# A change to a kernel

A Trainium2 kernel in raw Bass. Each change is traced through the code before it is run; then its result is given, and at the end why.

## The inputs

From the reference program:

~~~python
kernel_name = 'mk_adaln_d1_jaxref_r4_24379b'
_drawn_inputs = setup_inputs
def setup_inputs(seed: int=0):
    np.random.seed(seed)
    _w = jnp.asarray
    def _L0_attn_setup():
        import jax, jax.numpy as jnp
        import numpy as np
        H = 1024
        D = H // 4
        key = jax.random.key(seed)
        k1, k2, k3, k4, k5 = jax.random.split(key, 5)
        x = jax.random.normal(k1, (4, 1024, H), dtype=jnp.float32)
        s_in = 1.0 / np.sqrt(H)
        Wqkv = jax.random.normal(k2, (H, 3 * D), dtype=jnp.float32) * s_in
        bqkv = jax.random.normal(k3, (3 * D,), dtype=jnp.float32) * 0.01
        Wo = jax.random.normal(k4, (D, H), dtype=jnp.float32) * (1.0 / np.sqrt(D))
        bo = jax.random.normal(k5, (H,), dtype=jnp.float32) * 0.01
        return {'x': x, 'Wqkv': Wqkv, 'bqkv': bqkv, 'Wo': Wo, 'bo': bo}
    _L0_attn_in = _L0_attn_setup()
    def _L0_ffn_setup():
        import jax, jax.numpy as jnp
        import numpy as np
        LORA_RANK = 16
        LORA_ALPHA = 16
        LORA_SCALE = LORA_ALPHA / LORA_RANK
        key = jax.random.key(seed)
        k1, k2, k3, k4, k5 = jax.random.split(key, 5)
        B, S, D_IN, D_OUT, N_LORA, R = (8, 512, 1024, 1024, 3, LORA_RANK)
        std = 1.0 / np.sqrt(D_IN)
        x = jax.random.normal(k1, (B, S, D_IN), dtype=jnp.float32)
        weight = jax.random.truncated_normal(k2, -3.0, 3.0, (D_OUT, D_IN), dtype=jnp.float32) * std
        bias = jax.random.normal(k3, (D_OUT,), dtype=jnp.float32) * 0.01
        lora_A = jax.random.normal(k4, (N_LORA, R, D_IN), dtype=jnp.float32) * std
        lora_B = jax.random.normal(k5, (N_LORA, D_OUT, R), dtype=jnp.float32) * 0.02
        lora_start_indices = jnp.arange(4, dtype=jnp.int64) * 2
        return {'x': x, 'weight': weight, 'bias': bias, 'lora_A': lora_A, 'lora_B': lora_B, 'lora_start_indices': lora_start_indices}
    _L0_ffn_in = _L0_ffn_setup()
    _L0_c = _w((lambda *s: np.random.randn(*s).astype(np.float32) * 0.05)(4, 1024))
    _L0_wmod = _w((lambda *s: np.random.randn(*s).astype(np.float32) * 0.05)(1024, 6 * 1024) * 1024 ** (-0.5))
    _d = {'L0_attn_x': _L0_attn_in['x'], 'L0_attn_Wqkv': _L0_attn_in['Wqkv'], 'L0_attn_bqkv': _L0_attn_in['bqkv'], 'L0_attn_Wo': _L0_attn_in['Wo'], 'L0_attn_bo': _L0_attn_in['bo'], 'L0_ffn_weight': _L0_ffn_in['weight'], 'L0_ffn_bias': _L0_ffn_in['bias'], 'L0_ffn_lora_A': _L0_ffn_in['lora_A'], 'L0_ffn_lora_B': _L0_ffn_in['lora_B'], 'L0_ffn_lora_start_indices': _L0_ffn_in['lora_start_indices'], 'L0_c': _L0_c, 'L0_wmod': _L0_wmod}
    _x0 = _d['L0_attn_x']
    _d['L0_attn_x'] = jax.random.normal(jax.random.fold_in(jax.random.key(seed), 1), (4, 1024, 1024), dtype=_x0.dtype)
    del _x0
    return _d
def setup_inputs(seed=0):
    import zlib
    import numpy as np
    out = dict(_drawn_inputs(seed))
    spreads = {}
    factors = {'L0_attn_Wqkv': 3.772,
     'L0_attn_bqkv': 8.0,
     'L0_attn_Wo': 3.732,
     'L0_attn_bo': 64.0,
     'L0_ffn_bias': 64.0,
     'L0_ffn_lora_A': 4.094,
     'L0_ffn_lora_B': 4.12}
    for name, (base, spread) in spreads.items():
        noise = np.random.default_rng([zlib.crc32(name.encode()), seed]).standard_normal(out[name].shape)
        drawn = base * np.exp(spread * noise) if base else spread * noise
        out[name] = jnp.asarray(drawn.astype(out[name].dtype))
    for name, factor in factors.items():
        out[name] = (out[name] * factor).astype(out[name].dtype)
    return out
~~~

## The kernel

This version passes the check below. Parts that the changes do not touch are left out, as marked.

~~~python
from contextlib import ExitStack
import numpy as np
import concourse.bass as bass
from concourse import mybir
F32 = mybir.dt.float32
F32R = mybir.dt.float32r
I32 = mybir.dt.int32
ALU = mybir.AluOpType
ACT = mybir.ActivationFunctionType
AX_X = mybir.AxisListType.X
P = 128
B, S, H = 4, 1024, 1024
D = H // 4
CT = H // P
DT = D // P
BANK = 512
CHUNK = 512
QT = S // P
MODS = 6
SA, CA, GA, SB, CB, GB = range(MODS)
NL, RANK = 3, 16
LO_ROW = 64
WM = 7
EPS = 1e-5
SCALE = float(D) ** -0.5
LAST = B - 1
# ... lines 27 to 42 left out
    return {"ident": np.eye(P, dtype=np.float32), "sel": sel, "pick": pick, "which": which}
FIRST = [
    ("turn_c", (), "A", None), ("mod", (0, CA, 0), "D", None), ("mod", (0, CA, 1), "D", None),
    ("turn_lora", (), "B", None), ("stats", (0, 0)), ("mod_turn", (0, CA), "D", ("mod", (0, CA), 0)),
    ("mod", (1, SA, 0), "D", ("mod_turn", (0, CA), 0)), ("mod", (1, SA, 1), "D", None),
    ("mod_turn", (1, SA), "D", ("mod", (1, SA), 0)), ("norm", (0, 0)), ("w_split", (0,)),
    ("T", (0, 0, 0), "A", ("turn_c", (), 0)), ("T", (0, 0, 1), "B", ("turn_lora", (), 0)),
    ("stats", (0, 1)), ("w_split", (1,)), ("norm", (0, 1)), ("T", (0, 1, 0), "A", ("T", (0, 0, 0), 0)),
    ("T", (0, 1, 1), "C", None), ("w_split", (2,)), ("stats", (1, 0)), ("w_split", (3,)),
    ("mod", (2, GA, 0), "D", ("mod_turn", (1, SA), 0)), ("norm", (1, 0)),
    ("Q", (0, 0), "B", ("T", (0, 0, 1), 0)), ("mod", (2, GA, 1), "D", None),
    ("T", (1, 0, 0), "A", ("T", (0, 1, 0), 0)), ("Q", (0, 1), "B", None),
    ("T", (1, 0, 1), "C", ("T", (0, 1, 1), 0)), ("stats", (1, 1)),
    ("mod_turn", (2, GA), "D", ("mod", (2, GA), 0)), ("K", (0, 0), "A", ("T", (1, 0, 0), 0)),
    ("norm", (1, 1)), ("mod", (3, SB, 0), "D", ("mod_turn", (2, GA), 0)), ("K", (0, 1), "A", None),
    ("T", (1, 1, 0), "B", ("Q", (0,), 0)), ("mod", (3, SB, 1), "D", None),
    ("V", (0, 0), "C", ("T", (1, 0, 1), 0)), ("T", (1, 1, 1), "B", ("T", (1, 1, 0), 0)),
    ("mod_turn", (3, SB), "D", ("mod", (3, SB), 0)), ("V", (0, 1), "C", None),
    ("mod", (4, CB, 0), "D", ("mod_turn", (3, SB), 0)), ("Q", (1, 0), "B", ("T", (1, 1, 1), 0)),
    ("mod", (4, CB, 1), "D", None), ("Q", (1, 1), "B", None),
    ("mod_turn", (4, CB), "D", ("mod", (4, CB), 0)), ("mod", (5, GB, 0), "D", ("mod_turn", (4, CB), 0)),
    ("K", (1, 0), "A", ("K", (0,), 0)), ("mod", (5, GB, 1), "D", None), ("K", (1, 1), "A", None),
    ("mod_turn", (5, GB), "D", ("mod", (5, GB), 0)), ("V", (1, 0), "C", ("V", (0,), 0)),
    ("turn_wo", (), "D", ("mod_turn", (5, GB), 0)), ("gates", ()), ("gate", (), "D", ("turn_wo", (), 0)),
    ("V", (1, 1), "C", None), ("wo_lo", ()), ("row", (), "D", ("gate", (), 0)),
]
ATTENTION = [
    ("load_x", (0, 0)), ("S", (0,), "A", ("K", (1,), -1)), ("S", (1,), "B", ("Q", (1,), -1)),
    ("stats", (0, 0)), ("radd", (0,)), ("radd", (1,)), ("PT", (0,), "C", ("V", (1,), -1)),
    ("S", (2,), "A", ("S", (0,), 0)), ("norm", (0, 0)), ("PT", (1,), "D", ("row", (), -1)),
    ("S", (3,), "B", ("S", (1,), 0)), ("T", (0, 0, 0), "C", ("PT", (0,), 0)),
    ("PT", (2,), "D", ("PT", (1,), 0)), ("load_x", (0, 1)), ("S", (4,), "A", ("S", (2,), 0)),
    ("T", (0, 0, 1), "C", ("T", (0, 0, 0), 0)), ("stats", (0, 1)), ("PT", (3,), "D", ("PT", (2,), 0)),
    ("S", (5,), "B", ("S", (3,), 0)), ("PV", (0, 0), "C", ("T", (0, 0, 1), 0)), ("norm", (0, 1)),
    ("load_x", (1, 0)), ("PT", (4,), "D", ("PT", (3,), 0)), ("S", (6,), "A", ("S", (4,), 0)),
    ("PV", (0, 1), "C", None), ("PT", (5,), "D", ("PT", (4,), 0)), ("T", (0, 1, 0), "B", ("S", (5,), 0)),
    ("S", (7,), "B", ("T", (0, 1, 0), 0)), ("PT", (6,), "D", ("PT", (5,), 0)),
    ("O", (0,), "A", ("S", (6,), 0)), ("store", (0,)), ("load_r", (2,)),
    ("T", (0, 1, 1), "C", ("PV", (0,), 0)), ("stats", (1, 0)), ("O", (1,), "D", ("PT", (6,), 0)),
    ("store", (1,)), ("load_r", (3,)), ("norm", (1, 0)), ("K", (0, 0), "A", ("O", (0,), 0)), ("radd", (2,)),
    ("PT", (7,), "C", ("T", (0, 1, 1), 0)), ("radd", (3,)), ("K", (0, 1), "A", None),
    ("O", (2,), "D", ("O", (1,), 0)), ("store", (2,)), ("load_r", (4,)), ("O", (3,), "B", ("S", (7,), 0)),
    ("store", (3,)), ("load_r", (5,)), ("PV", (1, 0), "C", ("PT", (7,), 0)), ("radd", (4,)), ("radd", (5,)),
    ("T", (1, 0, 0), "D", ("O", (2,), 0)), ("PV", (1, 1), "C", None), ("O", (4,), "B", ("O", (3,), 0)),
    ("store", (4,)), ("load_r", (6,)), ("Q", (0, 0), "A", ("K", (0,), 0)),
    ("T", (1, 0, 1), "D", ("T", (1, 0, 0), 0)), ("load_x", (1, 1)), ("stats", (1, 1)),
    ("O", (5,), "C", ("PV", (1,), 0)), ("store", (5,)), ("load_r", (7,)), ("Q", (0, 1), "A", None),
    ("norm", (1, 1)), ("radd", (6,)), ("radd", (7,)), ("O", (6,), "B", ("O", (4,), 0)),
    ("T", (1, 1, 0), "D", ("T", (1, 0, 1), 0)), ("V", (0, 0), "A", ("Q", (0,), 0)), ("store", (6,)),
    ("O", (7,), "C", ("O", (5,), 0)), ("store", (7,)), ("load_wo", ()), ("load_next", (0,)),
    ("load_next", (1,)), ("T", (1, 1, 1), "D", ("T", (1, 1, 0), 0)), ("V", (0, 1), "A", None),
    ("gates", ()), ("Q", (1, 0), "B", ("O", (6,), 0)), ("gate", (), "D", ("T", (1, 1, 1), 0)),
    ("Q", (1, 1), "B", None), ("wo_lo", ()), ("K", (1, 0), "A", ("V", (0,), 0)), ("K", (1, 1), "A", None),
    ("row", (), "D", ("gate", (), 0)), ("V", (1, 0), "C", ("O", (7,), 0)), ("V", (1, 1), "C", None),
]
LAST_ATTENTION = [
    ("load_x", (0, 0)), ("load_stack", ()), ("load_rows", (0,)), ("load_rows", (1,)),
    ("S", (0,), "A", ("K", (1,), -1)), ("S", (1,), "B", ("Q", (1,), -1)), ("stats", (0, 0)), ("radd", (0,)),
    ("radd", (1,)), ("PT", (0,), "C", ("V", (1,), -1)), ("S", (2,), "A", ("S", (0,), 0)), ("norm", (0, 0)),
    ("PT", (1,), "D", ("row", (), -1)), ("S", (3,), "B", ("S", (1,), 0)),
    ("T", (0, 0, 0), "C", ("PT", (0,), 0)), ("PT", (2,), "D", ("PT", (1,), 0)), ("load_x", (0, 1)),
    ("S", (4,), "A", ("S", (2,), 0)), ("T", (0, 0, 1), "C", ("T", (0, 0, 0), 0)), ("stats", (0, 1)),
    ("PT", (3,), "D", ("PT", (2,), 0)), ("S", (5,), "B", ("S", (3,), 0)),
    ("PV", (0, 0), "C", ("T", (0, 0, 1), 0)), ("norm", (0, 1)), ("load_x", (1, 0)),
    ("PT", (4,), "D", ("PT", (3,), 0)), ("S", (6,), "A", ("S", (4,), 0)), ("PV", (0, 1), "C", None),
    ("PT", (5,), "D", ("PT", (4,), 0)), ("T", (0, 1, 0), "B", ("S", (5,), 0)),
    ("S", (7,), "B", ("T", (0, 1, 0), 0)), ("PT", (6,), "D", ("PT", (5,), 0)),
    ("O", (0,), "A", ("S", (6,), 0)), ("store", (0,)), ("load_r", (2,)),
    ("T", (0, 1, 1), "C", ("PV", (0,), 0)), ("stats", (1, 0)), ("O", (1,), "D", ("PT", (6,), 0)),
    ("store", (1,)), ("load_r", (3,)), ("norm", (1, 0)), ("PT", (7,), "C", ("T", (0, 1, 1), 0)),
    ("load_rows", (2,)), ("turn_w", (0,), "A", ("O", (0,), 0)), ("load_rows", (3,)),
    ("turn_w", (1,), "B", ("S", (7,), 0)), ("store_w2t", (0,)), ("radd", (2,)),
    ("O", (2,), "D", ("O", (1,), 0)), ("store", (2,)), ("load_r", (4,)), ("store_w2t", (1,)),
    ("load_rows", (4,)), ("turn_w", (2,), "A", ("turn_w", (0,), 0)), ("picks", ()), ("load_rows", (5,)),
    ("turn_w", (3,), "B", ("turn_w", (1,), 0)), ("store_w2t", (2,)), ("radd", (3,)),
    ("O", (3,), "C", ("PT", (7,), 0)), ("store", (3,)), ("load_r", (5,)),
    ("PV", (1, 0), "A", ("turn_w", (2,), 0)), ("radd", (4,)), ("PV", (1, 1), "A", None),
    ("store_w2t", (3,)), ("pick_a", (), "B", ("turn_w", (3,), 0)), ("turn_w", (4,), "D", ("O", (2,), 0)),
    ("load_rows", (6,)), ("O", (4,), "C", ("O", (3,), 0)), ("store", (4,)), ("load_r", (6,)),
    ("pick_b", (), "B", ("pick_a", (), 0)), ("turn_w", (5,), "D", ("turn_w", (4,), 0)), ("load_rows", (7,)),
    ("store_w2t", (4,)), ("store_w2t", (5,)), ("radd", (5,)), ("T", (1, 0, 0), "A", ("PV", (1,), 0)),
    ("O", (5,), "C", ("O", (4,), 0)), ("store", (5,)), ("load_r", (7,)),
    ("turn_w", (6,), "B", ("pick_b", (), 0)), ("T", (1, 0, 1), "D", ("turn_w", (5,), 0)), ("stats", (1, 1)),
    ("turn_w", (7,), "A", ("T", (1, 0, 0), 0)), ("radd", (6,)), ("store_w2t", (6,)), ("store_w2t", (7,)),
    ("load_x", (1, 1)), ("load_w2t", (0,)), ("load_w2t", (1,)), ("O", (6,), "C", ("O", (5,), 0)),
    ("store", (6,)), ("norm", (1, 1)), ("gates2", ()), ("gate2", (), "B", ("turn_w", (6,), 0)),
    ("T", (1, 1, 0), "A", ("turn_w", (7,), 0)), ("row2", (), "B", ("gate2", (), 0)),
    ("W", (0,), "D", ("T", (1, 0, 1), 0)), ("load_w2t", (2,)), ("W_lo", (0,)),
    ("W", (1,), "D", ("W", (0,), 0)), ("load_w2t", (3,)), ("W_lo", (1,)), ("radd", (7,)),
    ("T", (1, 1, 1), "C", ("O", (6,), 0)), ("W", (2,), "D", ("W", (1,), 0)), ("load_w2t", (4,)),
    ("O", (7,), "B", ("row2", (), 0)), ("store", (7,)), ("W_lo", (2,)), ("W", (3,), "D", ("W", (2,), 0)),
    ("load_w2t", (5,)), ("W_lo", (3,)),
]
ENTER_SECOND = [
    ("load_res", (0, 0, 0)), ("load_res", (0, 0, 1)), ("load_res", (0, 1, 0)), ("load_res", (0, 1, 1)),
    ("load_w2t", (6,)), ("load_w2t", (7,)), ("radd2", (0, 0, 0)),
    ("F", (0, 0, 0, 0), "A", ("T", (1, 1, 0), LAST)), ("W", (4,), "D", ("W", (3,), LAST)), ("W_lo", (4,)),
    ("F", (0, 0, 0, 1), "A", None), ("W", (5,), "D", ("W", (4,), 0)), ("W_lo", (5,)),
    ("F", (0, 0, 0, 2), "A", None), ("W", (6,), "D", ("W", (5,), 0)), ("W_lo", (6,)),
    ("F", (0, 0, 0, 3), "A", None), ("y_store", (0, 0, 0)), ("radd2", (0, 0, 1)),
# ... lines 143 to 150 left out
SECOND = [
# ... lines 152 to 186 left out
END = [
# ... lines 188 to 197 left out
OF_SECOND = ("picks", "pick_a", "pick_b", "gates2", "gate2", "row2", "turn_w", "W", "W_lo", "F",
             "radd2", "y_store", "load_rows", "store_w2t", "load_w2t", "load_res", "load_stack")
def build_block(nc, x, wqkv, bqkv, wo, bo, w2, bias, lora_a, lora_b, starts, c, wmod,
                k_ident, k_sel, k_pick, k_which, y):
    with ExitStack() as ctx:
        def sb(name, shape, dt=F32, at=ctx):
            return at.enter_context(nc.sbuf_tensor(name, shape, dt))
        def sem(name):
            return ctx.enter_context(nc.semaphore(name))
        x1_dram = nc.dram_tensor("x1_dram", [B * S, H], F32, kind="Internal").ap()
        w2t_dram = nc.dram_tensor("w2t_dram", [2 * CT // 2, P, 2 * BANK], F32, kind="Internal").ap()
        lora_dram = nc.dram_tensor("lora_dram", [2, P, H], F32, kind="Internal").ap()
        pair = {n: ctx.enter_context(nc.psum_tensor(f"pair{n}", [P, 2 * BANK], F32)) for n in "ABCD"}
# ... lines 211 to 234 left out
            a_both = sb("a_both", [P, H], F32R, at=early)
            b_raw = sb("b_raw", [P, CT, P], at=early)
            b_both = sb("b_both", [P, H], F32R, at=early)
# ... lines 238 to 259 left out
            wo_lo = sb("wo_lo", [P, DT, H], F32R, at=first)
# ... lines 261 to 277 left out
        pick_b = sb("pick_b", [P, 2, P], F32R)
# ... lines 279 to 296 left out
        st_lora = sem("st_lora")
# ... lines 298 to 312 left out
        lora_lo = sem("lora_lo")
# ... lines 314 to 329 left out
        h_lo_made = sem("h_lo_made")
        q_done, k_done, v_done = sem("q_done"), sem("k_done"), sem("v_done")
        q_hi_made, k_hi_made, v_hi_made = sem("q_hi_made"), sem("k_hi_made"), sem("v_hi_made")
        q_lo_made, k_lo_made, v_lo_made = sem("q_lo_made"), sem("k_lo_made"), sem("v_lo_made")
# ... lines 334 to 371 left out
        def round_no(stage, b, j, r):
            return 4 * (b + 1) + 2 * j + r + stage * 2 * 2 * B
        def turn_no(stage, b, j, r, half):
            return 2 * round_no(stage, b, j, r) + half
        def f_no(b, j, h, p):
            return QT * (b if j else b + 1) + 4 * j + 2 * h + p
        def wait(eng, s, value):
            if not isinstance(value, int) or value > 0:
                eng.wait_ge(s, value)
        def wait_emptied(eng, before, b, prep):
# ... lines 382 to 391 left out
            s, value = {
# ... lines 393 to 397 left out
                "T": lambda: (h_affine, 4 * turn_no(stage, b, *i) + 4),
                "Q": lambda: (q_lo_made, 2 * (2 * (b + 1) + i[0]) + 2),
                "K": lambda: (k_lo_made, 2 * (2 * (b + 1) + i[0]) + 2),
                "V": lambda: (v_lo_made, 2 * (2 * (b + 1) + i[0]) + 2),
                "gate": lambda: (wo_gated, DT * (b + 1) + DT),
                "row": lambda: (row_made, b + 2),
                "S": lambda: (exp_made, QT * b + i[0] + 1),
# ... lines 405 to 416 left out
        def h_parts(j, r, ct):
            where = (slice(None), slice(ct, ct + 2), slice(2 * r * P, 2 * (r + 1) * P))
            return (xs[:, :, ct * P:(ct + 2) * P].rearrange("p k (c n) -> p c k n", c=2),
                    h_hi[j][where].rearrange("p c (k n) -> p c k n", k=2),
                    h_lo[j][where].rearrange("p c (k n) -> p c k n", k=2))
        block = ctx.enter_context(nc.Block())
        @block.sync
        def _(sp):
            def load_xs(stage, b, j, r):
                wait(sp, h_lo_made, 2 * turn_no(stage, b, j, r, 0))
                src = x if stage == 0 else x1_dram
                if stage == 1:
                    for i in range(2):
                        wait(sp, st_x1[i], 16 * QT // 2 * (b + 2))
                for i in range(2):
                    row = (b + 1) * S + j * CHUNK + (2 * r + i) * P
                    sp.dma_start(xs[:, i, :], src[bass.ds(row, P), :]).then_inc(ld_xs[i], 16)
            def load_wm(n, q):
                slot, k = n % WM, n % CT
                wait(sp, mod_used, n - WM + 1)
                sp.dma_start(wm[:, slot, :], wmod[k * P:(k + 1) * P, q * H:(q + 1) * H]).then_inc(ld_wm[slot], 16)
            def load_residual(b, t):
                wait(sp, st_x1[t % 2], 16 * (QT // 2 * b + t // 2))
                sp.dma_start(xr[:, t % 2, :], x[bass.ds(b * S + t * P, P), :]).then_inc(ld_xr[t % 2], 16)
            def load_wo(b):
                wait(sp, pt_done, QT * (b + 1))
                sp.dma_start(probs[:, :, :], wo.rearrange("(d p) n -> p d n", p=P)).then_inc(ld_wo, 16)
            def load_rows(n):
                h, cp = n // 4, n % 4
                if n < 2:
                    sp.wait_ge(v_done, 4 * B)
                wait(sp, w2_turned, n - 1)
                src = w2[h * BANK:(h + 1) * BANK, cp * 2 * P:(cp + 1) * 2 * P]
                sp.dma_start(w2_rows[:, n % 2, :].rearrange("p (o c) -> p o c", o=4),
                             src.rearrange("(o p) c -> p o c", p=P)).then_inc(ld_rows[n % 2], 16)
            def store_w2t(n):
                sp.wait_ge(w2t_made, n + 1)
                sp.dma_start(w2t_dram[n], w2t[:, n % 2, :]).then_inc(st_w2t[n % 2], 16)
            def load_stack():
                sp.wait_ge(v_done, 4 * B)
                sp.dma_start(pick[:, :, :], k_pick.rearrange("s p n -> p s n")).then_inc(ld_stack, 16)
                sp.dma_start(a_stack[:, :].bitcast(F32), lora_dram[0]).then_inc(ld_stack, 16)
                sp.dma_start(b_stack[:, :].bitcast(F32), lora_dram[1]).then_inc(ld_stack, 16)
            def load_w2t(b, n):
                wait(sp, w_sum_made, 8 * (b + 1) + n - 1)
                sp.wait_ge(st_w2t[n % 2], 16 * 4)
                sp.dma_start(w2t[:, n % 2, :], w2t_dram[n]).then_inc(ld_w2t[n % 2], 16)
            def load_res(b, j, h, p):
                slot = 2 * h + p
                batch = b if j else b + 1
                if j == 0 and isinstance(b, int) and b < 0:
                    sp.wait_ge(o_done, QT * B)
                    for i in range(2):
                        sp.wait_ge(st_x1[i], 16 * QT // 2 * B)
                else:
                    sp.wait_ge(st_y[slot], 16 * (2 * batch + j))
                row = batch * S + j * CHUNK + p * 2 * P
                src = x1_dram[bass.ds(row, 2 * P), h * BANK:(h + 1) * BANK].rearrange("(t p) n -> p t n", p=P)
                sp.dma_start(res[:, slot, :].rearrange("p (t n) -> p t n", t=2), src).then_inc(ld_res[slot], 16)
            def step(entry, b, prep):
                what, i = entry[0], entry[1]
                if what in OF_SECOND:
                    b = prep[1]
                if what == "load_x":
                    load_xs(*prep, *i)
                elif what == "load_r":
                    load_residual(b, *i)
                elif what == "load_next":
                    load_residual(b + 1, *i)
                elif what == "load_wo":
                    load_wo(b)
                elif what == "load_rows":
                    load_rows(*i)
                elif what == "store_w2t":
                    store_w2t(*i)
                elif what == "load_stack":
                    load_stack()
                elif what == "load_w2t":
                    load_w2t(b, *i)
                elif what == "load_res":
                    load_res(b, *i)
# ... lines 498 to 535 left out
        def _(pool):
            nc.gpsimd.memset(power[:, :], -0.5).then_inc(g_step, 1)
            nc.gpsimd.memset(eps[:, :], EPS).then_inc(g_step, 1)
            pool.wait_ge(zeroed, 3)
            for at in (0, LO_ROW):
                pool.dma_start(a_raw[at:at + NL * RANK, :], lora_a.rearrange("n r d -> (n r) d")).then_inc(ld_lora, 16)
                for n in range(NL):
                    pool.dma_start(b_raw[:, :, at + n * RANK:at + (n + 1) * RANK],
                                   lora_b[n].rearrange("(t p) r -> p t r", p=P)).then_inc(ld_lora, 16)
            pool.dma_start(start_i[:, :], starts.partition_broadcast(P)).then_inc(ld_lora, 16)
            pool.dma_start(which[:, :], k_which).then_inc(ld_lora, 16)
            pool.dma_start(bqkvT[:, :], bqkv.rearrange("(f p) -> p f", p=P),
                               allow_slow_non_contiguous=True).then_inc(ld_lora, 16)
            pool.dma_start(boT[:, :], bo.rearrange("(f p) -> p f", p=P),
                               allow_slow_non_contiguous=True).then_inc(ld_lora, 16)
            pool.dma_start(biasT[:, :], bias.rearrange("(f p) -> p f", p=P),
                               allow_slow_non_contiguous=True).then_inc(ld_lora, 16)
            pool.wait_ge(lora_lo, 2)
            pool.dma_start(lora_dram[0], a_both[:, :].bitcast(F32)).then_inc(st_lora, 16)
            pool.dma_start(lora_dram[1], b_both[:, :].bitcast(F32)).then_inc(st_lora, 16)
            def step(entry, b, stage, prep):
                what, i = entry[0], entry[1]
                if what in OF_SECOND:
                    b = prep[1]
                if what == "stats":
                    n = round_no(*prep, *i)
                    pool.wait_ge(mv_made, 2 * n + 2)
                    nc.gpsimd.tensor_tensor(rstd[:, 0, :], mv[:, :, 1], eps[:, :], ALU.add).then_inc(var_eps, 1)
                    pool.wait_ge(var_eps, n + 1)
                    nc.gpsimd.tensor_tensor(rstd[:, 1, :], rstd[:, 0, :], power[:, :], ALU.pow).then_inc(rstd_made, 1)
                elif what == "radd":
                    t = i[0]
                    pool.wait_ge(ld_xr[t % 2], 16 * (QT // 2 * b + t // 2 + 1))
                    pool.wait_ge(row_made, b + 1)
                    xt = xr[:, t % 2, :]
                    nc.gpsimd.tensor_tensor(xt, xt, row_bc[:, :], ALU.add).then_inc(residual_made, 1)
                elif what == "store":
                    t = i[0]
                    pool.wait_ge(x1_made, QT * b + t + 1)
                    pool.dma_start(x1_dram[bass.ds(b * S + t * P, P), :], xr[:, t % 2, :]).then_inc(st_x1[t % 2], 16)
                elif what == "radd2":
                    j, h, p = i
                    n = f_no(b, j, h, p)
                    slot, batch = 2 * h + p, (b if j else b + 1)
                    pool.wait_ge(ld_res[slot], 16 * (2 * batch + j + 1))
                    pool.wait_ge(row2_made, batch + 1)
                    rt = res[:, slot, :].rearrange("p (t n) -> p t n", t=2)
                    row = row2_bc[:, h * BANK:(h + 1) * BANK].unsqueeze(1).to_broadcast([P, 2, BANK])
                    nc.gpsimd.tensor_tensor(rt, rt, row, ALU.add).then_inc(residual2_made, 1)
                elif what == "y_store":
                    j, h, p = i
                    n = f_no(b, j, h, p)
                    slot, batch = 2 * h + p, (b if j else b + 1)
                    pool.wait_ge(y_made, n + 1)
                    dst = y[bass.ds(batch * S + j * CHUNK + p * 2 * P, 2 * P), h * BANK:(h + 1) * BANK]
                    pool.dma_start(dst.rearrange("(t p) n -> p t n", p=P),
                                   res[:, slot, :].rearrange("p (t n) -> p t n", t=2)).then_inc(st_y[slot], 16)
            pool.wait_ge(g_step, 2)
            for entry in FIRST:
                step(entry, -1, 0, (0, -1))
# ... lines 596 to 607 left out
            for slot in range(4):
                pool.wait_ge(st_y[slot], 16 * 2 * B)
            pool.wait_ge(st_lora, 32)
        @block.scalar
        def _(act):
            def emptied_copy(dst, src, made):
                nc.scalar.activation(dst, src, ACT.Copy).then_inc(made, 1)
            def step(entry, b, stage, prep):
# ... lines 616 to 619 left out
                if what == "turn_lora":
                    act.wait_ge(ld_lora, 16 * 13)
                    nc.scalar.activation(a_both[:, :], a_raw[:, :], ACT.Copy).then_inc(lora_hi, 1)
                    act.wait_ge(lora_turned, 1)
                    nc.scalar.activation(b_both[:, :], ps[:, :], ACT.Copy).then_inc(lora_hi, 1)
                elif what == "mod":
                    if i[2] == 0:
# ... lines 627 to 636 left out
                elif what == "T":
# ... lines 638 to 640 left out
                    if stage == 0 and entry in FIRST and i == (1, 0, 0):
                        act.wait_ge(st_lora, 32)
                    if stage == 0 and i == (1, 0, 0) and not (isinstance(b, int) and b < 0):
                        act.wait_ge(pv_done, 4 * (b + 1))
# ... lines 645 to 662 left out
                                         ACT.Identity, bias=bqkvT[:, col + m:col + m + 1]).then_inc(made, 1)
                elif what == "V":
                    p = i[1]
                    act.wait_ge(v_done, 2 * (2 * (b + 1) + i[0]) + p + 1)
                    emptied_copy(v_hi[:, 4 * i[0] + 2 * p:4 * i[0] + 2 * p + 2, :],
                                 ps[:, p * BANK:(p + 1) * BANK].rearrange("p (t n) -> p t n", t=2), v_hi_made)
                elif what == "gate":
# ... lines 670 to 728 left out
            def n_slot(i):
                return i[0] % 2
# ... lines 731 to 743 left out
        def _(dve):
            chain = [0]
            def link(ins):
                chain[0] += 1
                ins.then_inc(v_step, 1)
                dve.wait_ge(v_step, chain[0])
            def step(entry, b, stage, prep):
# ... lines 751 to 820 left out
                elif what == "norm":
                    n = round_no(*prep, *i)
                    if i == (0, 0):
                        pst, pb = prep
                        wait(dve, h_affine, 4 * turn_no(pst, pb, 0, 0, 0))
                        if stage == 0 and isinstance(b, int) and b < 0:
                            dve.wait_ge(mod_made, 2)
# ... lines 828 to 834 left out
                elif what == "T":
                    j, r, half = i
                    n = turn_no(*prep, *i)
                    for sub in range(2):
                        h, hi, lo = h_parts(j, r, 4 * half + 2 * sub)
                        dve.wait_ge(h_hi_made, 2 * n + sub + 1)
                        nc.vector.tensor_tensor(lo, h, hi.bitcast(F32), ALU.subtract).then_inc(h_lo_made, 1)
                elif what in ("Q", "K"):
                    n = 2 * (b + 1) + i[0]
# ... lines 844 to 850 left out
                                                   ALU.add, ALU.subtract).then_inc(made, 1)
                elif what == "V":
                    p = i[1]
                    dve.wait_ge(v_hi_made, 2 * (2 * (b + 1) + i[0]) + p + 1)
                    where = (slice(None), slice(4 * i[0] + 2 * p, 4 * i[0] + 2 * p + 2), slice(None))
                    nc.vector.tensor_tensor(v_lo[where], ps[:, p * BANK:(p + 1) * BANK].rearrange("p (t n) -> p t n", t=2),
                                            v_hi[where].bitcast(F32), ALU.subtract).then_inc(v_lo_made, 1)
                elif what == "gates":
                    wait(dve, row_done, b + 1)
# ... lines 860 to 954 left out
        def _(pe):
            def product3(out, left, right, first, last):
                nc.tensor.matmul(out, left[0], right[0], start=first, stop=False)
                nc.tensor.matmul(out, left[0], right[1], start=False, stop=False)
                return nc.tensor.matmul(out, left[1], right[0], start=False, stop=last)
            def both(hi, lo, *where):
                return hi[(slice(None),) + where], lo[(slice(None),) + where]
            def spread(ps, col, done):
                for ct in range(CT):
                    last = nc.tensor.transpose(ps[:, ct * P:(ct + 1) * P], col[:, ct:ct + 1].to_broadcast([P, P]), ident[:, :])
                last.then_inc(done, 1)
            def step(entry, b, stage, prep):
# ... lines 967 to 1010 left out
                    last.then_inc(h_turned, 1)
                elif what in ("Q", "K", "V"):
                    j = i[0]
                    pe.wait_ge(h_lo_made, 2 * turn_no(0, b, j, 1, 1) + 2)
                    if stage == 0 and isinstance(b, int):
                        pe.wait_ge(w_lo_made, 8)
                    if what == "V":
                        for t in range(2 * i[1], 2 * i[1] + 2):
                            for ct in range(CT):
                                last = product3(ps[:, t * D:(t + 1) * D], both(h_hi[j], h_lo[j], ct, slice(t * P, (t + 1) * P)),
                                                both(w_hi, w_lo, ct, slice(2 * D, 3 * D)), ct == 0, ct == CT - 1)
                        last.then_inc(v_done, 1)
                    else:
                        m = i[1]
                        at = (0 if what == "Q" else D) + m * P
                        for ct in range(CT):
                            last = product3(ps[:, m * BANK:(m + 1) * BANK], both(w_hi, w_lo, ct, slice(at, at + P)),
                                            both(h_hi[j], h_lo[j], ct, slice(None)), ct == 0, ct == CT - 1)
                        last.then_inc(q_done if what == "Q" else k_done, 1)
                elif what == "turn_wo":
                    pe.wait_ge(ld_wo, 16)
# ... lines 1032 to 1057 left out
                elif what == "PV":
                    pe.wait_ge(v_lo_made, 4 * (b + 1))
                    pe.wait_ge(pt_lo_made, QT * b + 4 * i[0] + 4)
                    m = i[1]
# ... lines 1062 to 1132 left out
_INS = [
# ... lines 1134 to 1136 left out
def kernel(**inputs):
# ... lines 1138 to 1141 left out
    def give(name, a):
        arrays[f"in_{name}"] = a
        args.append(nc.dram_tensor(f"in_{name}", a.shape, mybir.dt.from_np(a.dtype), kind="ExternalInput").ap())
# ... lines 1145 to 1153 left out
    out = nc.dram_tensor("out_y", (B * S, H), F32, kind="ExternalOutput").ap()
# ... lines 1155 to 1158 left out
~~~

## The check

Each version is built for the chip and then run in the instruction-level simulator with its race detector on. The run must end, and the outputs must be finite and agree with the reference within bounds. A version can fail by a data race, a semaphore race, a deadlock, NaN or inf, wrong values, a read of memory that it has not written, or a refusal by the build. The simulator fills memory that was never written with NaN and refuses most reads of bytes that still belong to an earlier tile.

## Change 1, to the kernel above

~~~diff
--- before.py
+++ after.py
@@ -43,100 +43,101 @@
     return {"ident": np.eye(P, dtype=np.float32), "sel": sel, "pick": pick, "which": which}
 FIRST = [
     ("turn_c", (), "A", None), ("mod", (0, CA, 0), "D", None), ("mod", (0, CA, 1), "D", None),
-    ("turn_lora", (), "B", None), ("stats", (0, 0)), ("mod_turn", (0, CA), "D", ("mod", (0, CA), 0)),
+    ("stats", (0, 0)), ("mod_turn", (0, CA), "D", ("mod", (0, CA), 0)),
     ("mod", (1, SA, 0), "D", ("mod_turn", (0, CA), 0)), ("mod", (1, SA, 1), "D", None),
-    ("mod_turn", (1, SA), "D", ("mod", (1, SA), 0)), ("norm", (0, 0)), ("w_split", (0,)),
-    ("T", (0, 0, 0), "A", ("turn_c", (), 0)), ("T", (0, 0, 1), "B", ("turn_lora", (), 0)),
-    ("stats", (0, 1)), ("w_split", (1,)), ("norm", (0, 1)), ("T", (0, 1, 0), "A", ("T", (0, 0, 0), 0)),
-    ("T", (0, 1, 1), "C", None), ("w_split", (2,)), ("stats", (1, 0)), ("w_split", (3,)),
-    ("mod", (2, GA, 0), "D", ("mod_turn", (1, SA), 0)), ("norm", (1, 0)),
-    ("Q", (0, 0), "B", ("T", (0, 0, 1), 0)), ("mod", (2, GA, 1), "D", None),
+    ("mod_turn", (1, SA), "D", ("mod", (1, SA), 0)), ("norm", (0, 0)), ("turn_lora", (), "B", None),
+    ("w_split", (0,)), ("T", (0, 0, 0), "A", ("turn_c", (), 0)),
+    ("T", (0, 0, 1), "B", ("turn_lora", (), 0)), ("stats", (0, 1)), ("w_split", (1,)), ("norm", (0, 1)),
+    ("T", (0, 1, 0), "A", ("T", (0, 0, 0), 0)), ("T", (0, 1, 1), "C", None), ("w_split", (2,)),
+    ("stats", (1, 0)), ("w_split", (3,)), ("mod", (2, GA, 0), "D", ("mod_turn", (1, SA), 0)),
+    ("norm", (1, 0)), ("Q", (0, 0), "B", ("T", (0, 0, 1), 0)), ("mod", (2, GA, 1), "D", None),
     ("T", (1, 0, 0), "A", ("T", (0, 1, 0), 0)), ("Q", (0, 1), "B", None),
     ("T", (1, 0, 1), "C", ("T", (0, 1, 1), 0)), ("stats", (1, 1)),
     ("mod_turn", (2, GA), "D", ("mod", (2, GA), 0)), ("K", (0, 0), "A", ("T", (1, 0, 0), 0)),
     ("norm", (1, 1)), ("mod", (3, SB, 0), "D", ("mod_turn", (2, GA), 0)), ("K", (0, 1), "A", None),
-    ("T", (1, 1, 0), "B", ("Q", (0,), 0)), ("mod", (3, SB, 1), "D", None),
-    ("V", (0, 0), "C", ("T", (1, 0, 1), 0)), ("T", (1, 1, 1), "B", ("T", (1, 1, 0), 0)),
-    ("mod_turn", (3, SB), "D", ("mod", (3, SB), 0)), ("V", (0, 1), "C", None),
-    ("mod", (4, CB, 0), "D", ("mod_turn", (3, SB), 0)), ("Q", (1, 0), "B", ("T", (1, 1, 1), 0)),
-    ("mod", (4, CB, 1), "D", None), ("Q", (1, 1), "B", None),
+    ("T", (1, 1, 0), "C", ("T", (1, 0, 1), 0)), ("mod", (3, SB, 1), "D", None),
+    ("T", (1, 1, 1), "C", ("T", (1, 1, 0), 0)), ("Q", (1, 0), "B", ("Q", (0,), 0)),
+    ("mod_turn", (3, SB), "D", ("mod", (3, SB), 0)), ("Q", (1, 1), "B", None),
+    ("mod", (4, CB, 0), "D", ("mod_turn", (3, SB), 0)), ("K", (1, 0), "A", ("K", (0,), 0)),
+    ("mod", (4, CB, 1), "D", None), ("K", (1, 1), "A", None),
     ("mod_turn", (4, CB), "D", ("mod", (4, CB), 0)), ("mod", (5, GB, 0), "D", ("mod_turn", (4, CB), 0)),
-    ("K", (1, 0), "A", ("K", (0,), 0)), ("mod", (5, GB, 1), "D", None), ("K", (1, 1), "A", None),
-    ("mod_turn", (5, GB), "D", ("mod", (5, GB), 0)), ("V", (1, 0), "C", ("V", (0,), 0)),
-    ("turn_wo", (), "D", ("mod_turn", (5, GB), 0)), ("gates", ()), ("gate", (), "D", ("turn_wo", (), 0)),
-    ("V", (1, 1), "C", None), ("wo_lo", ()), ("row", (), "D", ("gate", (), 0)),
+    ("V", (1, 0), "C", ("T", (1, 1, 1), 0)), ("mod", (5, GB, 1), "D", None),
+    ("mod_turn", (5, GB), "D", ("mod", (5, GB), 0)), ("turn_wo", (), "D", ("mod_turn", (5, GB), 0)),
+    ("gates", ()), ("gate", (), "D", ("turn_wo", (), 0)), ("V", (1, 1), "C", None), ("wo_lo", ()),
+    ("row", (), "D", ("gate", (), 0)),
 ]
 ATTENTION = [
     ("load_x", (0, 0)), ("S", (0,), "A", ("K", (1,), -1)), ("S", (1,), "B", ("Q", (1,), -1)),
-    ("stats", (0, 0)), ("radd", (0,)), ("radd", (1,)), ("PT", (0,), "C", ("V", (1,), -1)),
-    ("S", (2,), "A", ("S", (0,), 0)), ("norm", (0, 0)), ("PT", (1,), "D", ("row", (), -1)),
-    ("S", (3,), "B", ("S", (1,), 0)), ("T", (0, 0, 0), "C", ("PT", (0,), 0)),
-    ("PT", (2,), "D", ("PT", (1,), 0)), ("load_x", (0, 1)), ("S", (4,), "A", ("S", (2,), 0)),
-    ("T", (0, 0, 1), "C", ("T", (0, 0, 0), 0)), ("stats", (0, 1)), ("PT", (3,), "D", ("PT", (2,), 0)),
-    ("S", (5,), "B", ("S", (3,), 0)), ("PV", (0, 0), "C", ("T", (0, 0, 1), 0)), ("norm", (0, 1)),
-    ("load_x", (1, 0)), ("PT", (4,), "D", ("PT", (3,), 0)), ("S", (6,), "A", ("S", (4,), 0)),
-    ("PV", (0, 1), "C", None), ("PT", (5,), "D", ("PT", (4,), 0)), ("T", (0, 1, 0), "B", ("S", (5,), 0)),
-    ("S", (7,), "B", ("T", (0, 1, 0), 0)), ("PT", (6,), "D", ("PT", (5,), 0)),
-    ("O", (0,), "A", ("S", (6,), 0)), ("store", (0,)), ("load_r", (2,)),
-    ("T", (0, 1, 1), "C", ("PV", (0,), 0)), ("stats", (1, 0)), ("O", (1,), "D", ("PT", (6,), 0)),
-    ("store", (1,)), ("load_r", (3,)), ("norm", (1, 0)), ("K", (0, 0), "A", ("O", (0,), 0)), ("radd", (2,)),
-    ("PT", (7,), "C", ("T", (0, 1, 1), 0)), ("radd", (3,)), ("K", (0, 1), "A", None),
-    ("O", (2,), "D", ("O", (1,), 0)), ("store", (2,)), ("load_r", (4,)), ("O", (3,), "B", ("S", (7,), 0)),
-    ("store", (3,)), ("load_r", (5,)), ("PV", (1, 0), "C", ("PT", (7,), 0)), ("radd", (4,)), ("radd", (5,)),
-    ("T", (1, 0, 0), "D", ("O", (2,), 0)), ("PV", (1, 1), "C", None), ("O", (4,), "B", ("O", (3,), 0)),
-    ("store", (4,)), ("load_r", (6,)), ("Q", (0, 0), "A", ("K", (0,), 0)),
+    ("stats", (0, 0)), ("radd", (0,)), ("V", (0, 0), "C", ("V", (1,), -1)), ("norm", (0, 0)),
+    ("PT", (0,), "D", ("row", (), -1)), ("V", (0, 1), "C", None), ("S", (2,), "A", ("S", (0,), 0)),
+    ("PT", (1,), "B", ("S", (1,), 0)), ("S", (3,), "D", ("PT", (0,), 0)), ("radd", (1,)),
+    ("T", (0, 0, 0), "C", ("V", (0,), 0)), ("PT", (2,), "B", ("PT", (1,), 0)),
+    ("S", (4,), "A", ("S", (2,), 0)), ("load_x", (0, 1)), ("T", (0, 0, 1), "C", ("T", (0, 0, 0), 0)),
+    ("PT", (3,), "B", ("PT", (2,), 0)), ("S", (5,), "D", ("S", (3,), 0)), ("stats", (0, 1)),
+    ("PV", (0, 0), "C", ("T", (0, 0, 1), 0)), ("norm", (0, 1)), ("load_x", (1, 0)),
+    ("S", (6,), "A", ("S", (4,), 0)), ("PV", (0, 1), "C", None), ("PT", (4,), "B", ("PT", (3,), 0)),
+    ("T", (0, 1, 0), "D", ("S", (5,), 0)), ("PT", (5,), "B", ("PT", (4,), 0)),
+    ("S", (7,), "A", ("S", (6,), 0)), ("O", (0,), "C", ("PV", (0,), 0)), ("store", (0,)), ("load_r", (2,)),
+    ("T", (0, 1, 1), "D", ("T", (0, 1, 0), 0)), ("stats", (1, 0)), ("PT", (6,), "B", ("PT", (5,), 0)),
+    ("O", (1,), "C", ("O", (0,), 0)), ("store", (1,)), ("load_r", (3,)), ("norm", (1, 0)),
+    ("K", (0, 0), "D", ("T", (0, 1, 1), 0)), ("radd", (2,)), ("PT", (7,), "B", ("PT", (6,), 0)),
+    ("radd", (3,)), ("K", (0, 1), "D", None), ("O", (2,), "C", ("O", (1,), 0)), ("store", (2,)),
+    ("load_r", (4,)), ("O", (3,), "A", ("S", (7,), 0)), ("store", (3,)), ("load_r", (5,)),
+    ("PV", (1, 0), "B", ("PT", (7,), 0)), ("radd", (4,)), ("radd", (5,)),
+    ("T", (1, 0, 0), "D", ("K", (0,), 0)), ("PV", (1, 1), "B", None), ("O", (4,), "A", ("O", (3,), 0)),
+    ("store", (4,)), ("load_r", (6,)), ("Q", (0, 0), "C", ("O", (2,), 0)),
     ("T", (1, 0, 1), "D", ("T", (1, 0, 0), 0)), ("load_x", (1, 1)), ("stats", (1, 1)),
-    ("O", (5,), "C", ("PV", (1,), 0)), ("store", (5,)), ("load_r", (7,)), ("Q", (0, 1), "A", None),
-    ("norm", (1, 1)), ("radd", (6,)), ("radd", (7,)), ("O", (6,), "B", ("O", (4,), 0)),
-    ("T", (1, 1, 0), "D", ("T", (1, 0, 1), 0)), ("V", (0, 0), "A", ("Q", (0,), 0)), ("store", (6,)),
-    ("O", (7,), "C", ("O", (5,), 0)), ("store", (7,)), ("load_wo", ()), ("load_next", (0,)),
-    ("load_next", (1,)), ("T", (1, 1, 1), "D", ("T", (1, 1, 0), 0)), ("V", (0, 1), "A", None),
-    ("gates", ()), ("Q", (1, 0), "B", ("O", (6,), 0)), ("gate", (), "D", ("T", (1, 1, 1), 0)),
-    ("Q", (1, 1), "B", None), ("wo_lo", ()), ("K", (1, 0), "A", ("V", (0,), 0)), ("K", (1, 1), "A", None),
-    ("row", (), "D", ("gate", (), 0)), ("V", (1, 0), "C", ("O", (7,), 0)), ("V", (1, 1), "C", None),
+    ("O", (5,), "B", ("PV", (1,), 0)), ("store", (5,)), ("load_r", (7,)), ("Q", (0, 1), "C", None),
+    ("norm", (1, 1)), ("radd", (6,)), ("radd", (7,)), ("O", (6,), "A", ("O", (4,), 0)),
+    ("T", (1, 1, 0), "D", ("T", (1, 0, 1), 0)), ("store", (6,)), ("O", (7,), "C", ("Q", (0,), 0)),
+    ("store", (7,)), ("load_wo", ()), ("load_next", (0,)), ("load_next", (1,)),
+    ("T", (1, 1, 1), "D", ("T", (1, 1, 0), 0)), ("Q", (1, 0), "B", ("O", (5,), 0)),
+    ("Q", (1, 1), "B", None), ("gates", ()), ("K", (1, 0), "A", ("O", (6,), 0)),
+    ("gate", (), "D", ("T", (1, 1, 1), 0)), ("K", (1, 1), "A", None), ("wo_lo", ()),
+    ("V", (1, 0), "C", ("O", (7,), 0)), ("row", (), "D", ("gate", (), 0)), ("V", (1, 1), "C", None),
 ]
 LAST_ATTENTION = [
-    ("load_x", (0, 0)), ("load_stack", ()), ("load_rows", (0,)), ("load_rows", (1,)),
-    ("S", (0,), "A", ("K", (1,), -1)), ("S", (1,), "B", ("Q", (1,), -1)), ("stats", (0, 0)), ("radd", (0,)),
-    ("radd", (1,)), ("PT", (0,), "C", ("V", (1,), -1)), ("S", (2,), "A", ("S", (0,), 0)), ("norm", (0, 0)),
-    ("PT", (1,), "D", ("row", (), -1)), ("S", (3,), "B", ("S", (1,), 0)),
-    ("T", (0, 0, 0), "C", ("PT", (0,), 0)), ("PT", (2,), "D", ("PT", (1,), 0)), ("load_x", (0, 1)),
-    ("S", (4,), "A", ("S", (2,), 0)), ("T", (0, 0, 1), "C", ("T", (0, 0, 0), 0)), ("stats", (0, 1)),
-    ("PT", (3,), "D", ("PT", (2,), 0)), ("S", (5,), "B", ("S", (3,), 0)),
-    ("PV", (0, 0), "C", ("T", (0, 0, 1), 0)), ("norm", (0, 1)), ("load_x", (1, 0)),
-    ("PT", (4,), "D", ("PT", (3,), 0)), ("S", (6,), "A", ("S", (4,), 0)), ("PV", (0, 1), "C", None),
-    ("PT", (5,), "D", ("PT", (4,), 0)), ("T", (0, 1, 0), "B", ("S", (5,), 0)),
-    ("S", (7,), "B", ("T", (0, 1, 0), 0)), ("PT", (6,), "D", ("PT", (5,), 0)),
-    ("O", (0,), "A", ("S", (6,), 0)), ("store", (0,)), ("load_r", (2,)),
-    ("T", (0, 1, 1), "C", ("PV", (0,), 0)), ("stats", (1, 0)), ("O", (1,), "D", ("PT", (6,), 0)),
-    ("store", (1,)), ("load_r", (3,)), ("norm", (1, 0)), ("PT", (7,), "C", ("T", (0, 1, 1), 0)),
-    ("load_rows", (2,)), ("turn_w", (0,), "A", ("O", (0,), 0)), ("load_rows", (3,)),
-    ("turn_w", (1,), "B", ("S", (7,), 0)), ("store_w2t", (0,)), ("radd", (2,)),
-    ("O", (2,), "D", ("O", (1,), 0)), ("store", (2,)), ("load_r", (4,)), ("store_w2t", (1,)),
-    ("load_rows", (4,)), ("turn_w", (2,), "A", ("turn_w", (0,), 0)), ("picks", ()), ("load_rows", (5,)),
-    ("turn_w", (3,), "B", ("turn_w", (1,), 0)), ("store_w2t", (2,)), ("radd", (3,)),
-    ("O", (3,), "C", ("PT", (7,), 0)), ("store", (3,)), ("load_r", (5,)),
-    ("PV", (1, 0), "A", ("turn_w", (2,), 0)), ("radd", (4,)), ("PV", (1, 1), "A", None),
-    ("store_w2t", (3,)), ("pick_a", (), "B", ("turn_w", (3,), 0)), ("turn_w", (4,), "D", ("O", (2,), 0)),
-    ("load_rows", (6,)), ("O", (4,), "C", ("O", (3,), 0)), ("store", (4,)), ("load_r", (6,)),
-    ("pick_b", (), "B", ("pick_a", (), 0)), ("turn_w", (5,), "D", ("turn_w", (4,), 0)), ("load_rows", (7,)),
-    ("store_w2t", (4,)), ("store_w2t", (5,)), ("radd", (5,)), ("T", (1, 0, 0), "A", ("PV", (1,), 0)),
-    ("O", (5,), "C", ("O", (4,), 0)), ("store", (5,)), ("load_r", (7,)),
-    ("turn_w", (6,), "B", ("pick_b", (), 0)), ("T", (1, 0, 1), "D", ("turn_w", (5,), 0)), ("stats", (1, 1)),
-    ("turn_w", (7,), "A", ("T", (1, 0, 0), 0)), ("radd", (6,)), ("store_w2t", (6,)), ("store_w2t", (7,)),
-    ("load_x", (1, 1)), ("load_w2t", (0,)), ("load_w2t", (1,)), ("O", (6,), "C", ("O", (5,), 0)),
-    ("store", (6,)), ("norm", (1, 1)), ("gates2", ()), ("gate2", (), "B", ("turn_w", (6,), 0)),
-    ("T", (1, 1, 0), "A", ("turn_w", (7,), 0)), ("row2", (), "B", ("gate2", (), 0)),
-    ("W", (0,), "D", ("T", (1, 0, 1), 0)), ("load_w2t", (2,)), ("W_lo", (0,)),
-    ("W", (1,), "D", ("W", (0,), 0)), ("load_w2t", (3,)), ("W_lo", (1,)), ("radd", (7,)),
-    ("T", (1, 1, 1), "C", ("O", (6,), 0)), ("W", (2,), "D", ("W", (1,), 0)), ("load_w2t", (4,)),
-    ("O", (7,), "B", ("row2", (), 0)), ("store", (7,)), ("W_lo", (2,)), ("W", (3,), "D", ("W", (2,), 0)),
-    ("load_w2t", (5,)), ("W_lo", (3,)),
+    ("load_x", (0, 0)), ("load_stack", ()), ("S", (0,), "A", ("K", (1,), -1)),
+    ("S", (1,), "B", ("Q", (1,), -1)), ("stats", (0, 0)), ("radd", (0,)),
+    ("V", (0, 0), "C", ("V", (1,), -1)), ("norm", (0, 0)), ("PT", (0,), "D", ("row", (), -1)),
+    ("V", (0, 1), "C", None), ("S", (2,), "A", ("S", (0,), 0)), ("PT", (1,), "B", ("S", (1,), 0)),
+    ("S", (3,), "D", ("PT", (0,), 0)), ("radd", (1,)), ("T", (0, 0, 0), "C", ("V", (0,), 0)),
+    ("PT", (2,), "B", ("PT", (1,), 0)), ("S", (4,), "A", ("S", (2,), 0)), ("load_rows", (0,)),
+    ("load_rows", (1,)), ("load_x", (0, 1)), ("T", (0, 0, 1), "C", ("T", (0, 0, 0), 0)),
+    ("PT", (3,), "B", ("PT", (2,), 0)), ("S", (5,), "D", ("S", (3,), 0)), ("stats", (0, 1)),
+    ("PV", (0, 0), "C", ("T", (0, 0, 1), 0)), ("norm", (0, 1)), ("S", (6,), "A", ("S", (4,), 0)),
+    ("PV", (0, 1), "C", None), ("PT", (4,), "B", ("PT", (3,), 0)), ("load_rows", (2,)),
+    ("turn_w", (0,), "B", ("PT", (4,), 0)), ("turn_w", (1,), "C", ("PV", (0,), 0)), ("load_rows", (3,)),
+    ("T", (0, 1, 0), "D", ("S", (5,), 0)), ("PT", (5,), "B", ("turn_w", (0,), 0)),
+    ("S", (7,), "A", ("S", (6,), 0)), ("O", (0,), "C", ("turn_w", (1,), 0)), ("store", (0,)),
+    ("store_w2t", (0,)), ("load_r", (2,)), ("T", (0, 1, 1), "D", ("T", (0, 1, 0), 0)), ("load_x", (1, 0)),
+    ("stats", (1, 0)), ("PT", (6,), "B", ("PT", (5,), 0)), ("O", (1,), "C", ("O", (0,), 0)),
+    ("store", (1,)), ("store_w2t", (1,)), ("load_r", (3,)), ("norm", (1, 0)), ("load_rows", (4,)),
+    ("turn_w", (2,), "D", ("T", (0, 1, 1), 0)), ("load_rows", (5,)), ("radd", (2,)),
+    ("turn_w", (3,), "D", ("turn_w", (2,), 0)), ("PT", (7,), "B", ("PT", (6,), 0)), ("store_w2t", (2,)),
+    ("store_w2t", (3,)), ("radd", (3,)), ("O", (2,), "C", ("O", (1,), 0)), ("store", (2,)),
+    ("load_r", (4,)), ("load_rows", (6,)), ("turn_w", (4,), "D", ("turn_w", (3,), 0)),
+    ("O", (3,), "A", ("S", (7,), 0)), ("store", (3,)), ("load_r", (5,)),
+    ("PV", (1, 0), "B", ("PT", (7,), 0)), ("radd", (4,)), ("load_rows", (7,)), ("radd", (5,)),
+    ("turn_w", (5,), "D", ("turn_w", (4,), 0)), ("store_w2t", (4,)), ("PV", (1, 1), "B", None),
+    ("store_w2t", (5,)), ("O", (4,), "A", ("O", (3,), 0)), ("store", (4,)), ("load_r", (6,)),
+    ("T", (1, 0, 0), "D", ("turn_w", (5,), 0)), ("T", (1, 0, 1), "C", ("O", (2,), 0)), ("load_x", (1, 1)),
+    ("turn_w", (6,), "D", ("T", (1, 0, 0), 0)), ("O", (5,), "B", ("PV", (1,), 0)), ("store", (5,)),
+    ("load_r", (7,)), ("turn_w", (7,), "C", ("T", (1, 0, 1), 0)), ("store_w2t", (6,)), ("picks", ()),
+    ("store_w2t", (7,)), ("load_w2t", (0,)), ("load_w2t", (1,)), ("pick_a", (), "B", ("O", (5,), 0)),
+    ("stats", (1, 1)), ("pick_b", (), "D", ("turn_w", (6,), 0)), ("radd", (6,)), ("radd", (7,)),
+    ("O", (6,), "A", ("O", (4,), 0)), ("store", (6,)), ("norm", (1, 1)),
+    ("W", (0,), "D", ("pick_b", (), 0)), ("load_w2t", (2,)), ("W_lo", (0,)),
+    ("W", (1,), "B", ("pick_a", (), 0)), ("load_w2t", (3,)), ("W_lo", (1,)), ("gates2", ()),
+    ("gate2", (), "D", ("W", (0,), 0)), ("T", (1, 1, 0), "C", ("turn_w", (7,), 0)),
+    ("O", (7,), "B", ("W", (1,), 0)), ("store", (7,)), ("row2", (), "D", ("gate2", (), 0)),
+    ("T", (1, 1, 1), "C", ("T", (1, 1, 0), 0)), ("W", (2,), "D", ("row2", (), 0)), ("load_w2t", (4,)),
+    ("W_lo", (2,)), ("W", (3,), "D", ("W", (2,), 0)), ("load_w2t", (5,)), ("W_lo", (3,)),
 ]
 ENTER_SECOND = [
     ("load_res", (0, 0, 0)), ("load_res", (0, 0, 1)), ("load_res", (0, 1, 0)), ("load_res", (0, 1, 1)),
     ("load_w2t", (6,)), ("load_w2t", (7,)), ("radd2", (0, 0, 0)),
-    ("F", (0, 0, 0, 0), "A", ("T", (1, 1, 0), LAST)), ("W", (4,), "D", ("W", (3,), LAST)), ("W_lo", (4,)),
+    ("F", (0, 0, 0, 0), "A", ("O", (6,), LAST)), ("W", (4,), "D", ("W", (3,), LAST)), ("W_lo", (4,)),
     ("F", (0, 0, 0, 1), "A", None), ("W", (5,), "D", ("W", (4,), 0)), ("W_lo", (5,)),
     ("F", (0, 0, 0, 2), "A", None), ("W", (6,), "D", ("W", (5,), 0)), ("W_lo", (6,)),
     ("F", (0, 0, 0, 3), "A", None), ("y_store", (0, 0, 0)), ("radd2", (0, 0, 1)),
@@ -375,6 +376,8 @@
             return 2 * round_no(stage, b, j, r) + half
         def f_no(b, j, h, p):
             return QT * (b if j else b + 1) + 4 * j + 2 * h + p
+        def v_no(b, j, p):
+            return 4 * (b + 1) + p if j else 4 * b + 2 + p
         def wait(eng, s, value):
             if not isinstance(value, int) or value > 0:
                 eng.wait_ge(s, value)
@@ -398,7 +401,7 @@
                 "T": lambda: (h_affine, 4 * turn_no(stage, b, *i) + 4),
                 "Q": lambda: (q_lo_made, 2 * (2 * (b + 1) + i[0]) + 2),
                 "K": lambda: (k_lo_made, 2 * (2 * (b + 1) + i[0]) + 2),
-                "V": lambda: (v_lo_made, 2 * (2 * (b + 1) + i[0]) + 2),
+                "V": lambda: (v_lo_made, v_no(b, i[0], 1) + 1),
                 "gate": lambda: (wo_gated, DT * (b + 1) + DT),
                 "row": lambda: (row_made, b + 2),
                 "S": lambda: (exp_made, QT * b + i[0] + 1),
@@ -550,14 +553,15 @@
                                allow_slow_non_contiguous=True).then_inc(ld_lora, 16)
             pool.dma_start(biasT[:, :], bias.rearrange("(f p) -> p f", p=P),
                                allow_slow_non_contiguous=True).then_inc(ld_lora, 16)
-            pool.wait_ge(lora_lo, 2)
-            pool.dma_start(lora_dram[0], a_both[:, :].bitcast(F32)).then_inc(st_lora, 16)
-            pool.dma_start(lora_dram[1], b_both[:, :].bitcast(F32)).then_inc(st_lora, 16)
             def step(entry, b, stage, prep):
                 what, i = entry[0], entry[1]
                 if what in OF_SECOND:
                     b = prep[1]
-                if what == "stats":
+                if what == "turn_lora":
+                    pool.wait_ge(lora_lo, 2)
+                    pool.dma_start(lora_dram[0], a_both[:, :].bitcast(F32)).then_inc(st_lora, 16)
+                    pool.dma_start(lora_dram[1], b_both[:, :].bitcast(F32)).then_inc(st_lora, 16)
+                elif what == "stats":
                     n = round_no(*prep, *i)
                     pool.wait_ge(mv_made, 2 * n + 2)
                     nc.gpsimd.tensor_tensor(rstd[:, 0, :], mv[:, :, 1], eps[:, :], ALU.add).then_inc(var_eps, 1)
@@ -663,7 +667,7 @@
                                          ACT.Identity, bias=bqkvT[:, col + m:col + m + 1]).then_inc(made, 1)
                 elif what == "V":
                     p = i[1]
-                    act.wait_ge(v_done, 2 * (2 * (b + 1) + i[0]) + p + 1)
+                    act.wait_ge(v_done, v_no(b, i[0], p) + 1)
                     emptied_copy(v_hi[:, 4 * i[0] + 2 * p:4 * i[0] + 2 * p + 2, :],
                                  ps[:, p * BANK:(p + 1) * BANK].rearrange("p (t n) -> p t n", t=2), v_hi_made)
                 elif what == "gate":
@@ -851,7 +855,7 @@
                                                    ALU.add, ALU.subtract).then_inc(made, 1)
                 elif what == "V":
                     p = i[1]
-                    dve.wait_ge(v_hi_made, 2 * (2 * (b + 1) + i[0]) + p + 1)
+                    dve.wait_ge(v_hi_made, v_no(b, i[0], p) + 1)
                     where = (slice(None), slice(4 * i[0] + 2 * p, 4 * i[0] + 2 * p + 2), slice(None))
                     nc.vector.tensor_tensor(v_lo[where], ps[:, p * BANK:(p + 1) * BANK].rearrange("p (t n) -> p t n", t=2),
                                             v_hi[where].bitcast(F32), ALU.subtract).then_inc(v_lo_made, 1)
@@ -1011,7 +1015,8 @@
                     last.then_inc(h_turned, 1)
                 elif what in ("Q", "K", "V"):
                     j = i[0]
-                    pe.wait_ge(h_lo_made, 2 * turn_no(0, b, j, 1, 1) + 2)
+                    if what != "V" or j == 1:
+                        pe.wait_ge(h_lo_made, 2 * turn_no(0, b, j, 1, 1) + 2)
                     if stage == 0 and isinstance(b, int):
                         pe.wait_ge(w_lo_made, 8)
                     if what == "V":
~~~

### Trace

1. The hunks, in order.
- FIRST: `turn_lora` goes from before `stats (0,0)` to after `norm (0,0)`. `T (1,1,0)` and `T (1,1,1)` go from pair B to C. `V (0,0)` and `V (0,1)` leave.
- ATTENTION: `V (0,*)` opens the list on C, in place of the two near its end. The pairs of PT, S, O, PV, K and Q are dealt anew.
- LAST_ATTENTION: gains `V (0,*)`. `turn_w`, `picks`, `pick_a`, `pick_b`, `gates2`, `gate2`, `row2` and `W` move.
- ENTER_SECOND: the first F on A now follows `O (6,)`.
- New `v_no`, used by the emptied table, ACT and DVE.
- Pool: the `lora_lo` wait and both `lora_dram` stores move into a `turn_lora` step.
- PE: V with j=0 no longer waits on `h_lo_made`.

2. Counts of V. `v_no` returns `4 * (b + 1) + p if j else 4 * b + 2 + p`.
- FIRST, b=-1: V(1,0) and V(1,1) give 0 and 1, so the waits are for 1 and 2.
- ATTENTION b=0: V(0,*) gives 2, 3; V(1,*) gives 4, 5.
- b=2: V(0,*) gives 10, 11; V(1,*) gives 12, 13.
- LAST_ATTENTION b=3: V(0,*) gives 14, 15, waits 15 and 16.

Each number equals the count of earlier V steps. The table entry `v_no(b, i[0], 1) + 1` for the previous V(1) at b=0 is 2, which is what FIRST makes.

3. Does PV still see both halves of v? `pe.wait_ge(v_lo_made, 4 * (b + 1))`: at b=0, 2 come from FIRST and 2 from V(0,*), so 4. At b=3 it is 14+2=16. V(0,*) precedes PV(0,0) on every list, so nothing waits on a later item. The next batch's V(1,*) comes after PV(1,1) on PE, and ACT writes `v_hi` only after `v_done`; the Trainium skill, on TensorE, has matmuls complete in program order. The old v is therefore read out first.

4. Can V(0,*) read `h_hi[0]` too early or too late? The wait `2 * turn_no(0, b, 0, 1, 1) + 2` with the present b would name the next batch's turns, which come later on PE; the guard `if what != "V" or j == 1` drops it. Q(0) and K(0) on PE in the preceding list already waited for that value with the proper b, so the read is covered. Overwriting: `T (0,0,0)` for the next batch follows V(0,1) on PE, and also waits for C emptied by V(0). ACT fills `h_hi[0]` only behind these transposes, and DVE fills `h_lo[0]` after `h_hi_made`. PT cannot share memory with h[0], since `T (0,0,0)` fills that midway through the PTs. Both directions hold.

5. `load_stack` and `load_rows` for n<2 wait for `v_done` 4*B = 16. The total is 2 + 3*4 + 2 = 16, reached at V(0,1) of LAST_ATTENTION. SP has issued `load_x (0,0)` before `load_stack`; V(0,1) needs nothing that SP issues later. The last reads of `w_hi` and `w_lo` precede the loads. DVE and ACT writes to the second half's own buffers sit after their own V(0,1) step.

6. Pairs in FIRST. A: turn_c, T000, T010, T100, K0, K1. B: turn_lora, T001, Q0, Q1. C: T011, T101, T110, T111, V1. D: mods, turn_wo, gate, row. Every named predecessor is the last user.

7. Pairs in ATTENTION. A: S0, S2, S4, S6, S7, O3, O4, O6, K1. B: S1, PT1 to PT7, PV1, O5, Q1. C: V0, T000, T001, PV0, O0, O1, O2, Q0, O7, V1. D: PT0, S3, S5, T010, T011, K0, T100, T101, T110, T111, gate, row. All references match, and the ends K1, Q1, V1, row are those the loop entry names.

8. Pairs in LAST_ATTENTION. A: S0, S2, S4, S6, S7, O3, O4, O6. B: S1, PT1-4, turn_w0, PT5-7, PV1, O5, pick_a, W1, O7. C: V0, T000, T001, PV0, turn_w1, O0, O1, O2, T101, turn_w7, T110, T111. D: PT0, S3, S5, T010, T011, turn_w2 to 5, T100, turn_w6, pick_b, W0, gate2, row2, W2, W3. A now ends at O6, the new F reference. B, C and D end at O7, T111 and W3 as before, which matters for the ENTER_SECOND entries left out.

9. Pool and lora. Could `wait_ge(lora_lo, 2)` lock up? DVE reaches `turn_lora` after norm(0,0), which needs `rstd_made` from Pool's `stats (0,0)`, listed before Pool's `turn_lora`. ACT's `ld_lora` 16*13: 8 lora loads plus 5 is 13, all issued before the steps. `T (1,0,0)` on ACT still waits `st_lora` 32 and its store is issued long before. Q, the printed reader of `bqkvT`, stays after `turn_lora`. Closed.

10. SP in LAST_ATTENTION. `load_rows(2)` waits `w2_turned` 1: turn_w(0) needs only rows 0. `load_rows(3)` waits 2. `load_x (1,0)` waits for T011, whose predecessors O0 and turn_w1 have their data. `load_rows(4)` waits 3: turn_w(2) uses rows 2 and the slot freed by `store_w2t(0)`, earlier on SP. `load_rows(7)` waits 6, turn_w(5), with store 3 ahead. `load_w2t(0)` waits for 4 stores on slot 0 (0,2,4,6), all issued. `load_r` 2 to 7 each wait for a store whose O has its residual. No cycle appears.

11. `S (6,)` now precedes `PT (4,)` on PE, where the earlier list had PT4 first. `load_wo` loads the whole `probs` in two rows of H, suggesting two slots, so exp of S6 would reuse tile 4's slot. Is this guarded by more than PE order? The ACT step for S is left out. With a `pt_done` wait there is no cycle: PT4 on PE needs PT3's emptying and PV(0,*), all before S6's exp on ACT or independent of it. The guard itself stays open.

12. `W (0,)` and `W (1,)` now precede `gates2` and `gate2`. If W took the gate, that would lock up or read it early. The W and gate2 bodies are left out; the printed `w_sum_made` only frees `w2t`. Also open. `row2_made` still comes before radd2. K0 follows S7 in both the old and the new ATTENTION, so that reuse stays ordered.

13. The printed waits, counts and pairs all agree with the new order. The riskiest printed access is V(0,*) reading `h_hi[0]` and `w_hi` a list later; T000's place behind V(0) on C and `v_done` 16 close it. What remains is S6 ahead of PT4 (a race if unguarded) and W ahead of gate2 (a hang if dependent), neither shown. The forecast is a pass.

Verdict before the run: it passes the check (chance of passing: 77 in 100).

### Result

The version passed the check.

## Why change 1 passed

A near version deadlocked:

~~~text
DeadlockException: Deadlock detected!
simulate(): machine quiescent with 45 timeline(s) still parked — deadlock:
  core 0 I-1148: parked on SemWait { wait: SyncWait { sync_type: semaphore, id: 160, ant_name: Some("h_turned"), wait_mode: sem_ge_imm, wait_value: Some(1), wait_reg: None }, receive_overhead_ns: 8 }
  core 0 I-1986: parked on SemWait { wait: SyncWait { sync_type: semaphore, id: 158, ant_name: Some("rstd_made"), wait_mode: sem_ge_imm, wait_value: Some(1), wait_reg: None }, receive_overhead_ns: 7 }
[cut]
~~~

From that version to this one (the hunks that bear on the fault; 3 others are left out):

~~~diff
--- before.py
+++ after.py
@@ -554,12 +554,13 @@
             pool.dma_start(biasT[:, :], bias.rearrange("(f p) -> p f", p=P),
                                allow_slow_non_contiguous=True).then_inc(ld_lora, 16)
-            pool.wait_ge(lora_lo, 2)
-            pool.dma_start(lora_dram[0], a_both[:, :].bitcast(F32)).then_inc(st_lora, 16)
-            pool.dma_start(lora_dram[1], b_both[:, :].bitcast(F32)).then_inc(st_lora, 16)
             def step(entry, b, stage, prep):
                 what, i = entry[0], entry[1]
                 if what in OF_SECOND:
                     b = prep[1]
-                if what == "stats":
+                if what == "turn_lora":
+                    pool.wait_ge(lora_lo, 2)
+                    pool.dma_start(lora_dram[0], a_both[:, :].bitcast(F32)).then_inc(st_lora, 16)
+                    pool.dma_start(lora_dram[1], b_both[:, :].bitcast(F32)).then_inc(st_lora, 16)
+                elif what == "stats":
                     n = round_no(*prep, *i)
                     pool.wait_ge(mv_made, 2 * n + 2)
~~~

The place most easily broken is Pool's wait for `lora_lo` in FIRST. The change moves `turn_lora` behind `norm (0,0)`, so DVE's share of it comes after a norm that needs `rstd_made`, which only Pool's `stats` step increments. This version puts `pool.wait_ge(lora_lo, 2)` under `if what == "turn_lora":`, and FIRST lists `stats (0,0)` earlier, so Pool issues the `ALU.pow` with `.then_inc(rstd_made, 1)` before it stops for the lora rows.

The near version kept that wait above `def step`, ahead of every Pool step. Pool then waited for DVE's `turn_lora`, while the norm ahead of it waited for Pool. The message shows I-1986 parked on `rstd_made` at 1, the first increment. I-1148, parked on `h_turned` at 1, is likely downstream, since the first T needs the norm's output. The message is cut and does not print the `lora_lo` wait, and DVE's `turn_lora` body and part of its `norm` body are left out. The original kernel had the early wait too; there `turn_lora` stood before `stats (0,0)` and `norm (0,0)`, which protected it.

The rule comes from the code: each engine walks its list in order, so a wait must not precede the step that feeds its producer. The new V order holds because `v_no` counts V steps in list order and `PV` waits for `4 * (b + 1)`.

On a chip. No chip run of this version is shown, and a pass in the simulator leaves that open.

The trace in hindsight. The forecast was right. Step 9 decided it: Pool's `stats (0,0)` comes before Pool's `turn_lora`, which is the very order the near version lacked. Steps 2 and 3 recount correctly: at b=3 the V waits are 15 and 16, and PV waits for 16. Step 9's 8 plus 5 loads give 13. Steps 11 and 12 rested on left-out S, W and gate2 bodies. The pass settles them for the simulator: no race from S6 ahead of PT4 was reported, and W ahead of gate2 did not hang. Step 9 also took norm's need for `rstd_made` from unprinted lines; the near version's message supports it.

To carry over. When a step is moved later in a list that several engines walk, check for waits on its result that stand outside the list, and ask whether the waiting engine still owes an increment that the moved step's producer needs first.
